# Overlapping the layer-norm front end and the shared expert: Pool takes early weight splits, tile search moves under the first matmuls, shared-expert buffers and banks are re-planned

A Trainium2 kernel in raw Bass, reviewed for correctness before it was run.

## The reference

~~~python
import numpy as np
import jax
import jax.numpy as jnp
def _softmax(x, axis=-1):
    return jax.nn.softmax(x, axis=axis)
def _gelu(x):
    return jax.nn.gelu(x, approximate=True)
def _silu(x):
    return jax.nn.silu(x)
def _sigmoid(x):
    return jax.nn.sigmoid(x)
def _layernorm(x, axis=-1, eps=1e-05):
    m = jnp.mean(x, axis=axis, keepdims=True)
    v = jnp.var(x, axis=axis, keepdims=True)
    return (x - m) / jnp.sqrt(v + eps)
def _scatter_add(tgt, idx, src, axis=0):
    return tgt.at[idx].add(src)
def _segment_sum(src, seg, n):
    return jax.ops.segment_sum(src, seg, n)
kernel_name = 'mk_gnn_ffn_d1_gnn_r16_9cabc9'
def setup_inputs(seed: int=0):
    np.random.seed(seed)
    _w = jnp.asarray
    def _rec_inputs():
        import jax
        import jax.numpy as jnp
        _gk = jax.random.key(seed)
        x = -0.0002117 + 1 * jax.random.normal(jax.random.fold_in(_gk, 1), (625, 1024), jnp.float32)
        _s = jax.random.randint(jax.random.fold_in(_gk, 2), (5000,), 0, 625, jnp.int32)
        _d = jax.random.randint(jax.random.fold_in(_gk, 3), (5000,), 0, 625, jnp.int32)
        _loop = jnp.arange(625, dtype=jnp.int32)
        src = jnp.concatenate([_s, _d, _loop])
        dst = jnp.concatenate([_d, _s, _loop])
        _o = jnp.argsort(dst, stable=True)
        src = src[_o]
        dst = dst[_o]
        return (x, src, dst)
    x, src, dst = _rec_inputs()
    def _L0_gnn_setup():
        import jax, jax.numpy as jnp
        import numpy as np
        N_NODES = 25000
        N_EDGES = 25000
        D = 1024
        def _sage_layer(h, edge_src, edge_dst, deg_inv, W_self, W_neigh, b):
            msg = h[edge_src]
            agg = jax.ops.segment_sum(msg, edge_dst, num_segments=h.shape[0])
            mean = agg * deg_inv[:, None]
            return h @ W_self + mean @ W_neigh + b
        key = jax.random.key(seed)
        ks = jax.random.split(key, 8)
        s = 1.0 / np.sqrt(D)
        return {'x': jax.random.normal(ks[0], (N_NODES, D), dtype=jnp.float32), 'edge_src': jax.random.randint(ks[1], (N_EDGES,), 0, N_NODES, dtype=jnp.int32), 'edge_dst': jax.random.randint(ks[2], (N_EDGES,), 0, N_NODES, dtype=jnp.int32), 'W_self0': jax.random.normal(ks[3], (D, D), dtype=jnp.float32) * s, 'W_neigh0': jax.random.normal(ks[4], (D, D), dtype=jnp.float32) * s, 'b0': jnp.zeros((D,), dtype=jnp.float32), 'W_self1': jax.random.normal(ks[5], (D, D), dtype=jnp.float32) * s, 'W_neigh1': jax.random.normal(ks[6], (D, D), dtype=jnp.float32) * s, 'b1': jnp.zeros((D,), dtype=jnp.float32)}
    _L0_gnn_all = _L0_gnn_setup()
    _L0_gnn_in = {k: v for k, v in _L0_gnn_all.items() if k in ('W_self0', 'W_neigh0', 'b0', 'W_self1', 'W_neigh1', 'b1')}
    del _L0_gnn_all
    def _L0_ffn_setup():
        import jax, jax.numpy as jnp
        import numpy as np
        HIDDEN_SIZE = 1024
        NUM_EXPERTS = 8
        MOE_INTERMEDIATE_SIZE = 1408
        NUM_EXPERTS_PER_TOK = 2
        SHARED_EXPERT_INTERMEDIATE_SIZE = 176
        B, T = (2, 1024)
        W_SCALE = 0.02
        key = jax.random.key(seed)
        ks = jax.random.split(key, 8)
        H, E, I, SI = (HIDDEN_SIZE, NUM_EXPERTS, MOE_INTERMEDIATE_SIZE, SHARED_EXPERT_INTERMEDIATE_SIZE)
        return {'x': jax.random.normal(ks[0], (B, T, H), jnp.float32), 'gate_w': jax.random.normal(ks[1], (E, H), jnp.float32) * W_SCALE, 'experts_gate_up': jax.random.normal(ks[2], (E, 2 * I, H), jnp.float32) * W_SCALE, 'experts_down': jax.random.normal(ks[3], (E, H, I), jnp.float32) * W_SCALE, 'shared_gate_w': jax.random.normal(ks[4], (SI, H), jnp.float32) * W_SCALE, 'shared_up_w': jax.random.normal(ks[5], (SI, H), jnp.float32) * W_SCALE, 'shared_down_w': jax.random.normal(ks[6], (H, SI), jnp.float32) * W_SCALE, 'shared_expert_gate_w': jax.random.normal(ks[7], (1, H), jnp.float32) * W_SCALE}
    _L0_ffn_all = _L0_ffn_setup()
    _L0_ffn_in = {k: v for k, v in _L0_ffn_all.items() if k in ('gate_w', 'experts_gate_up', 'experts_down', 'shared_gate_w', 'shared_up_w', 'shared_down_w', 'shared_expert_gate_w')}
    del _L0_ffn_all
    return {'x': x, 'src': src, 'dst': dst, 'L0_gnn_W_self0': _L0_gnn_in['W_self0'], 'L0_gnn_W_neigh0': _L0_gnn_in['W_neigh0'], 'L0_gnn_b0': _L0_gnn_in['b0'], 'L0_gnn_W_self1': _L0_gnn_in['W_self1'], 'L0_gnn_W_neigh1': _L0_gnn_in['W_neigh1'], 'L0_gnn_b1': _L0_gnn_in['b1'], 'L0_ffn_gate_w': _L0_ffn_in['gate_w'], 'L0_ffn_experts_gate_up': _L0_ffn_in['experts_gate_up'], 'L0_ffn_experts_down': _L0_ffn_in['experts_down'], 'L0_ffn_shared_gate_w': _L0_ffn_in['shared_gate_w'], 'L0_ffn_shared_up_w': _L0_ffn_in['shared_up_w'], 'L0_ffn_shared_down_w': _L0_ffn_in['shared_down_w'], 'L0_ffn_shared_expert_gate_w': _L0_ffn_in['shared_expert_gate_w']}
def reference(x, src, dst, L0_gnn_W_self0, L0_gnn_W_neigh0, L0_gnn_b0, L0_gnn_W_self1, L0_gnn_W_neigh1, L0_gnn_b1, L0_ffn_gate_w, L0_ffn_experts_gate_up, L0_ffn_experts_down, L0_ffn_shared_gate_w, L0_ffn_shared_up_w, L0_ffn_shared_down_w, L0_ffn_shared_expert_gate_w):
    import jax
    import jax.numpy as jnp
    def _L0_gnn_ref(x, edge_src, edge_dst, W_self0, W_neigh0, b0, W_self1, W_neigh1, b1):
        import jax, jax.numpy as jnp
        import numpy as np
        N_NODES = 25000
        N_EDGES = 25000
        D = 1024
        def _sage_layer(h, edge_src, edge_dst, deg_inv, W_self, W_neigh, b):
            msg = h[edge_src]
            agg = jax.ops.segment_sum(msg, edge_dst, num_segments=h.shape[0])
            mean = agg * deg_inv[:, None]
            return h @ W_self + mean @ W_neigh + b
        N = x.shape[0]
        deg = jax.ops.segment_sum(jnp.ones_like(edge_dst, dtype=x.dtype), edge_dst, num_segments=N)
        deg_inv = 1.0 / jnp.maximum(deg, 1.0)
        h = jax.nn.relu(_sage_layer(x, edge_src, edge_dst, deg_inv, W_self0, W_neigh0, b0))
        out = _sage_layer(h, edge_src, edge_dst, deg_inv, W_self1, W_neigh1, b1)
        return out
    def _L0_ffn_ref(x, gate_w, experts_gate_up, experts_down, shared_gate_w, shared_up_w, shared_down_w, shared_expert_gate_w):
        import jax, jax.numpy as jnp
        import numpy as np
        HIDDEN_SIZE = 1024
        NUM_EXPERTS = 8
        MOE_INTERMEDIATE_SIZE = 1408
        NUM_EXPERTS_PER_TOK = 2
        SHARED_EXPERT_INTERMEDIATE_SIZE = 176
        B, T = (2, 1024)
        W_SCALE = 0.02
        Bx, Tx, H = x.shape
        E = gate_w.shape[0]
        I = experts_down.shape[2]
        x_flat = x.reshape(Bx * Tx, H)
        logits = x_flat @ gate_w.T
        scores = jax.nn.softmax(logits, axis=-1)
        _, topk_ids = jax.lax.top_k(scores, NUM_EXPERTS_PER_TOK)
        in_topk = jax.nn.one_hot(topk_ids, E, dtype=x.dtype).sum(axis=1)
        w = scores * in_topk
        gu = jnp.einsum('nh,eih->nei', x_flat, experts_gate_up)
        g, u = (gu[..., :I], gu[..., I:])
        h = jax.nn.silu(g) * u
        expert_out = jnp.einsum('nei,ehi->neh', h, experts_down)
        out = jnp.einsum('neh,ne->nh', expert_out, w)
        shared = jax.nn.silu(x_flat @ shared_gate_w.T) * (x_flat @ shared_up_w.T) @ shared_down_w.T
        shared_weight = jax.nn.sigmoid(x_flat @ shared_expert_gate_w.T)
        out = out + shared_weight * shared
        return out.reshape(Bx, Tx, H)
    x = x + _L0_gnn_ref(_layernorm(x, axis=-1), src, dst, L0_gnn_W_self0, L0_gnn_W_neigh0, L0_gnn_b0, L0_gnn_W_self1, L0_gnn_W_neigh1, L0_gnn_b1)
    x = x + _L0_ffn_ref(_layernorm(x, axis=-1)[None], L0_ffn_gate_w, L0_ffn_experts_gate_up, L0_ffn_experts_down, L0_ffn_shared_gate_w, L0_ffn_shared_up_w, L0_ffn_shared_down_w, L0_ffn_shared_expert_gate_w)[0]
    return x
_drawn_inputs = setup_inputs
def setup_inputs(seed=0):
    import zlib
    import numpy as np
    out = dict(_drawn_inputs(seed))
    spreads = {'L0_gnn_b0': (0.0, 0.1), 'L0_gnn_b1': (0.0, 0.1)}
    factors = {'L0_ffn_shared_expert_gate_w': 22.479}
    for name, (base, spread) in spreads.items():
        noise = np.random.default_rng([zlib.crc32(name.encode()), seed]).standard_normal(out[name].shape)
        drawn = base * np.exp(spread * noise) if base else spread * noise
        out[name] = jnp.asarray(drawn.astype(out[name].dtype))
    for name, factor in factors.items():
        out[name] = (out[name] * factor).astype(out[name].dtype)
    return out
~~~

## The kernel before

This version passed the check below.

Parts that the change does not touch are left out, as marked.

~~~python
import numpy as np
import concourse.bass as bass
from concourse import mybir
from contextlib import ExitStack, contextmanager
F32 = mybir.dt.float32
F32R = mybir.dt.float32r
F16 = mybir.dt.float16
I32 = mybir.dt.int32
ALU = mybir.AluOpType
ACT = mybir.ActivationFunctionType
AX = mybir.AxisListType
N = 625
TP = 125
NT = 5
D = 1024
KC = 8
NE = 8
NEDGE = 10625
EC = NEDGE // TP
GE = 5
NG = EC // GE
RING = 15
HW = 314
IC = 11
NB = 5
YROWS = 2 * N + NB * 128
UNIT = 2048
NRAW = 4
NHL = 2
SW = 362
EPS = 1e-5
# ... lines 32 to 36 left out
class Engine:
# ... lines 38 to 44 left out
    def wait(self, *tokens):
        for sem, n in tokens:
            if n > self.seen.get(id(sem), 0):
                self.seen[id(sem)] = n
                self.ops.append(lambda e, s=sem, v=n: e.wait_ge(s, v))
    def run(self, fn):
        self.ops.append(fn)
    def do(self, fn, counter=None):
        c = counter or self.main
        c.n += c.step
        self.ops.append(lambda e, s=c.sem, k=c.step: fn(e).then_inc(s, k))
        return (c.sem, c.n)
    def then(self, fn):
        self.wait(self.do(fn))
    @contextmanager
# ... lines 60 to 82 left out
def build(nc, x, src, dst, b0, b1, wn0, ws0, wn1, ws1, sgu, sd, wgu, wd, out):
    ctx = ExitStack()
    with ctx:
        def sem(name):
            return ctx.enter_context(nc.semaphore(name))
        def sb(name, shape, dt):
            return ctx.enter_context(nc.sbuf_tensor(name, shape, dt))
# ... lines 90 to 149 left out
        def at(name, shape, dt, offset):
            return nc.alloc_sbuf_tensor_at(name, shape, dt, offset=base + offset)
        R1, R2, RA, XR, RX = 0, 40960, 81920, 107520, 128000
        hTh = at("hTh", [128, KC, 640], F32R, R1)
        hTl = at("hTl", [128, KC, 640], F32R, R1 + 20480)
        z2h = at("z2h", [128, NT, D], F32R, R1)
        z2l = at("z2l", [128, NT, D], F32R, R1 + 20480)
        x1 = at("x1", [128, NT, D], F32, R2)
        h1 = at("h1", [128, NT, D], F32, R2 + 20480)
        zh = at("zh", [128, KC, NT, 128], F32R, R2)
        zl = at("zl", [128, KC, NT, 128], F32R, R2 + 20480)
# ... lines 161 to 163 left out
        x2Tl = at("x2Tl", [128, KC, 640], F32R, R2 + 20480)
        ath = at("ath", [128, NT, 640], F32R, RA)
        atl = at("atl", [128, NT, 640], F32R, RA + 12800)
        an = at("an", [128, NT, 640], F32, XR)
        srci = at("srci", [128, EC], I32, XR + 16384)
        dsti = at("dsti", [128, EC], I32, XR + 16736)
        xres = at("xres", [128, NT, D], F32, XR)
        onehot = [at("ohA", [128, 10, 2, 640], F16, RA), at("ohB", [128, 4, 2, 640], F16, XR + 4096),
                  at("ohC", [128, 1, 2, 640], F16, RX)]
        ohs = [t[:, i, 0, :] for t, n in zip(onehot, (10, 4, 1)) for i in range(n)]
        ohd = [t[:, i, 1, :] for t, n in zip(onehot, (10, 4, 1)) for i in range(n)]
        r32 = [at(f"r32{i}", [128, 640], F32, RX + 2560 * i) for i in range(2)]
        b1t = at("b1t", [1, D], F32, RX + 5120)
        x2 = [at(f"x2{i}", [128, D], F32, RX + 4096 * i) for i in range(2)]
        hsTh = at("hsTh", [128, 2, 640], F32R, RA)
        hsTl = at("hsTl", [128, 2, 640], F32R, RA + 5120)
        hs = at("hs", [128, NT, 176], F32, RA + 10240)
        sg = [at(f"sg{i}", [128, 176], F32, RA + 13760 + 704 * i) for i in range(2)]
        Pm = at("Pm", [128, NT, 640], F16, R1 + 16384)
        gt = at("gt", [128, NT, NE, NE], F32, R1 + 35584)
        eq = at("eq", [128, NT, NE, NE], F32, R1 + 36864)
        XTh = at("XTh", [128, NB, KC, 128], F32R, R1)
        XTl = at("XTl", [128, NB, KC, 128], F32R, R1 + 20480)
        eTh = at("eTh", [128, NB, IC, 128], F32R, R2)
        eTl = at("eTl", [128, NB, IC, 128], F32R, R2 + 28160)
        Xg = [at(f"Xg{i}", [128, D], F32, 97280 + 4096 * i) for i in range(2)]
        yst = [at(f"yst{i}", [128, 512], F32, 107520 + 2048 * i) for i in range(3)]
# ... lines 191 to 193 left out
        gtl = at("gtl", [128, NT, NE, NE], F32, 107520)
        wh.append(at("wh2", [128, UNIT], F32R, 117760))
        wl.append(at("wl2", [128, UNIT], F32R, 125952))
        wh.append(at("wh3", [128, UNIT], F32R, R1))
        wl.append(at("wl3", [128, UNIT], F32R, R1 + 8192))
        acc = at("acc", [128, NT, D], F32, R1)
        ylo = at("ylo", [128, NT, D], F32, R1 + 20480)
        yhi = at("yhi", [128, NT, D], F32, R2)
        at("end", [128, 8], F32, RX + 9216)
        ps = ctx.enter_context(nc.psum_tensor("ps", [128, 4096], F32))
        def bank(k):
            return ps[:, 512 * k:512 * k + 512]
        x2d = nc.dram_tensor("x2d", [N, D], F32, kind="Internal").ap()
        yd = nc.dram_tensor("yd", [YROWS, D], F32, kind="Internal").ap()
        accd = nc.dram_tensor("accd", [N, D], F32, kind="Internal").ap()
        pe, act, dve, pool, sp = (Engine(sem(f"s_{n}"), k) for n, k in (
            ("pe", mybir.EngineType.PE), ("act", mybir.EngineType.Activation), ("dve", mybir.EngineType.DVE),
            ("pool", mybir.EngineType.Pool), ("sp", mybir.EngineType.SP)))
        def registers(eng, into, ap, top):
            eng.run(lambda e: into.extend(nc.values_load_multi_w_load_instructions(
                ap, engines=[eng.kind], min_val=0, max_val=top, bass_reorder=False)[1]))
# ... lines 215 to 226 left out
        U_SH = 16
        U_FF = 19
        for e in range(NE):
            units += [(wgu[e, c], 128, UNIT) for c in range(IC)]
            for half in range(2):
                units += [(wd[e, half, :, 2048 * d:min(2048 * d + 2048, 5632)], 128, min(2048, 5632 - 2048 * d))
                          for d in range(3)]
        raw_dma = [dma_counter(f"s_raw{i}") for i in range(NRAW)]
        loaded, conv_hi, conv_lo, unit_done = {}, {}, {}, {}
        next_conv = [0]
        t_accd, last_z2 = [], []
        def slot(u):
            if u == U_FF - 1:
                return 3
            return u % 2 if u < U_FF else (u - U_FF) % 3
        def lay_there(u):
            if u == U_FF - 1:
                return [last_z2[0]]
            if u == U_FF + 2:
                return [t_accd[0]]
            if u < U_FF + 2:
                last = u - 2 if u < U_FF else u - 3
            else:
                last = u - 3
            return [unit_done[last]] if last >= 0 else []
        def load(u):
            ap, p, n = units[u]
            if u >= NRAW:
                sp.wait(conv_hi[u - NRAW], conv_lo[u - NRAW])
            loaded[u] = sp.do(lambda e: e.dma_start(raw[u % NRAW][0:p, 0:n], ap), raw_dma[u % NRAW])
        def convert(u):
            if u >= len(units):
                return
            assert u == next_conv[0]
            next_conv[0] += 1
            load_ahead(u)
            _, p, n = units[u]
            r, h, l = raw[u % NRAW], wh[slot(u)], wl[slot(u)]
            act.wait(loaded[u])
            act.wait(*lay_there(u))
            dve.wait(*lay_there(u))
            conv_hi[u] = act.do(lambda e: e.activation(h[0:p, 0:n], r[0:p, 0:n], ACT.Copy))
            dve.wait(loaded[u], conv_hi[u])
            conv_lo[u] = dve.do(lambda e: e.tensor_tensor(l[0:p, 0:n], r[0:p, 0:n], h[0:p, 0:n].bitcast(F32),
                                                          ALU.subtract))
        next_load = [0]
        def load_ahead(u):
            while next_load[0] <= min(u + NRAW - 1, len(units) - 1):
                if next_load[0] >= NRAW and next_load[0] - NRAW not in conv_lo:
                    break
                load(next_load[0])
                next_load[0] += 1
        s_i, s_c, s_z = (dma_counter(n) for n in ("s_i", "s_c", "s_z"))
        t_x = [sp.do(lambda e, j=j: e.dma_start(x1[0:TP, j, :], x_t[:, j, :]), dma_counter(f"s_x{j}in"))
               for j in range(NT)]
        t_edges = act.do(lambda e: e.dma_start(srci[0:TP, :], src), s_i)
        t_edges = act.do(lambda e: e.dma_start(dsti[0:TP, :], dst), s_i)
        t_small = act.do(lambda e: e.dma_start(b0t[:, :], b0), s_c)
        t_mem = pool.do(lambda e: e.memset(ident[:, :], 0.0))
        pool.do(lambda e: e.memset(ones[:, :], 1.0))
        pool.do(lambda e: e.memset(ones16[:, :], 1.0))
        pool.do(lambda e: e.memset(tri[:, :], 1.0))
        pool.do(lambda e: e.memset(zero16[:, :], 0.0))
        pool.do(lambda e: e.memset(before[:, :, :], 1.0))
        pool.do(lambda e: e.iota(tokid[:, :], [[TP, NT]], base=0, channel_multiplier=1,
                                 allow_small_or_imprecise_dtypes=True))
        t_mem = pool.do(lambda e: e.iota(iota[:, :], [[1, 642]], base=0, channel_multiplier=0,
                                         allow_small_or_imprecise_dtypes=True))
        pool.wait(t_mem)
        pool.do(lambda e: e.affine_select(out=ident[:, :], in_=ident[:, :], compare_op=ALU.not_equal, fill=1.0,
                                          base=0, pattern=[[-1, 128]], channel_multiplier=1))
        pool.do(lambda e: e.affine_select(out=tri[:, :], in_=tri[:, :], compare_op=ALU.is_gt, fill=0.0,
                                          base=0, pattern=[[1, 128]], channel_multiplier=-1))
        t_const = pool.do(lambda e: e.affine_select(out=before[:, :, :], in_=before[:, :, :], compare_op=ALU.is_gt,
                                                    fill=0.0, base=0, pattern=[[1, NE], [-1, NE]],
                                                    channel_multiplier=0))
        def layer_norm_stats(src_ap, j):
            for half in range(2):
                half_stats(src_ap, j, half)
# ... lines 306 to 308 left out
        def layer_norm_deviation(j):
# ... lines 310 to 314 left out
            return t
        def layer_norm_apply(dst_ap, src_ap, j, t):
            dve.wait(t)
            dve.then(lambda e: e.reciprocal(rs[0:TP, j:j + 1], sd_[0:TP, j:j + 1]))
# ... lines 319 to 321 left out
        def split_from_psum(hi_ap, lo_ap, p_ap, ready, banks):
# ... lines 323 to 326 left out
            for k in banks:
                free[k] = (th, tl)
            return th, tl
        def turn(src_ap, j, hT, lT):
            for q in range(2):
                k = 6 + q
                pe.wait(*free[k])
                pe.wait(t_const)
                def mm(e, q=q, k=k):
                    for i in range(4):
                        r = e.transpose(bank(k)[:, TP * i:TP * i + TP], src_ap[:, 128 * (4 * q + i):128 * (4 * q + i) + 128],
                                        ident[0:TP, 0:TP])
                    return r
                t = pe.do(mm)
                o = (slice(None), slice(4 * q, 4 * q + 4), slice(TP * j, TP * j + TP))
                last = split_from_psum(hT[o], lT[o], bank(k)[:, 0:500].rearrange("p (a b) -> p a b", a=4), t, [k])
            return last
        load_ahead(0)
        pool.do(lambda e: e.iota(thr[:, :], [[128, 4]], base=128, channel_multiplier=0,
                                 allow_small_or_imprecise_dtypes=True))
        for t in onehot:
            t_pad = pool.do(lambda e, t=t: e.memset(t[:, :, 0, 626:HW * 2], 1.0))
        t_pad = pool.do(lambda e: e.memset(hTh[:, :, 625:640].bitcast(F32), 0.0))
        t_pad = pool.do(lambda e: e.memset(hTl[:, :, 625:640].bitcast(F32), 0.0))
        ts, th_ = [], []
        for j in range(NT):
            dve.wait(t_x[j])
            ts.append(layer_norm_stats(x1[0:TP, j, :], j))
            if j:
                th_.append(layer_norm_apply(h1[0:TP, j - 1, :], x1[0:TP, j - 1, :], j - 1, ts[j - 1]))
        th_.append(layer_norm_apply(h1[0:TP, NT - 1, :], x1[0:TP, NT - 1, :], NT - 1, ts[NT - 1]))
        for j in range(NT):
            pe.wait(th_[j])
            if j == 3:
                convert(0)
            t_hT = turn(h1[0:TP, j, :], j, hTh, hTl)
        convert(1)
        dve.wait(t_edges, t_const, t_pad)
        dve.do(lambda e: e.tensor_copy(srcf[0:TP, :], srci[0:TP, :]))
        dve.then(lambda e: e.tensor_copy(dstf[0:TP, :], dsti[0:TP, :]))
        grouped = dstf[0:TP, :].rearrange("p (g c) -> p g c", c=GE)
        dve.do(lambda e: e.tensor_reduce(first[0:TP, :], grouped, AX.X, ALU.min))
        t = dve.do(lambda e: e.tensor_reduce(last[0:TP, :], grouped, AX.X, ALU.max))
        pe.wait(t)
        def ends_of_groups(e):
            e.transpose(bank(5)[0:NG, 0:TP], first[0:TP, :], ident[0:TP, 0:TP])
            return e.transpose(bank(5)[0:NG, 128:128 + TP], last[0:TP, :], ident[0:TP, 0:TP])
        dve.wait(pe.do(ends_of_groups))
        dve.do(lambda e: e.tensor_reduce(ends[0:NG, 0:1], bank(5)[0:NG, 0:TP], AX.X, ALU.min))
        dve.then(lambda e: e.tensor_reduce(ends[0:NG, 1:2], bank(5)[0:NG, 128:128 + TP], AX.X, ALU.max))
        dve.then(lambda e: e.tensor_tensor(over[0:NG], ends[0:NG, :].unsqueeze(2).to_broadcast([NG, 2, 4]),
                                           thr[0:NG, :].unsqueeze(1).to_broadcast([NG, 2, 4]), ALU.is_ge))
        pe.wait(dve.do(lambda e: e.tensor_reduce(tiles[0:NG, :], over[0:NG], AX.X, ALU.add)))
        def row_of_tiles(e):
            e.transpose(bank(5)[0:1, 256:256 + NG], tiles[0:NG, 0:1], ident[0:NG, 0:NG])
            return e.transpose(bank(5)[0:1, 256 + NG:256 + 2 * NG], tiles[0:NG, 1:2], ident[0:NG, 0:NG])
        dve.wait(pe.do(row_of_tiles))
        t_win = dve.do(lambda e: e.tensor_copy(win[:, :], bank(5)[0:1, 256:256 + 2 * NG]))
        free[5] = (t_win,)
        oh_t, oh_read = {}, {}
        def one_hots(cs):
            for c in cs:
                if c >= RING:
                    dve.wait(oh_read[(c - RING) // GE])
                dve.do(lambda e, c=c: e.tensor_scalar(ohs[c % RING][0:TP, 0:626], iota[0:TP, 0:626],
                                                      srcf[0:TP, c:c + 1], None, ALU.is_equal))
                oh_t[c] = dve.do(lambda e, c=c: e.tensor_scalar(ohd[c % RING][0:TP, :], iota[0:TP, 0:640],
                                                                dstf[0:TP, c:c + 1], None, ALU.is_equal))
        def tokens_by_weights(u0, hT, lT, ready, evac, bias=None):
            pe.wait(*ready)
            for half in range(2):
                for kq in range(2):
                    u = u0 + 2 * half + kq
                    pe.wait(conv_hi[u], conv_lo[u])
                    for j in range(NT):
                        if kq == 0:
                            pe.wait(*free[j])
                        def mm(e, half=half, kq=kq, j=j, u=u):
                            if bias is not None and kq == 0:
                                e.matmul(bank(j)[0:TP, :], ones[0:1, 0:TP], bias[0:1, 512 * half:512 * half + 512],
                                         start=True, stop=False)
                            for i in range(4):
                                k = 4 * kq + i
                                a, b = hT[:, k, TP * j:TP * j + TP], lT[:, k, TP * j:TP * j + TP]
                                wv, wlv = (w[slot(u)][:, 512 * i:512 * i + 512] for w in (wh, wl))
                                first = k == 0 and bias is None
                                e.matmul(bank(j)[0:TP, :], a, wlv, start=first, stop=False)
                                e.matmul(bank(j)[0:TP, :], a, wv, start=False, stop=False)
                                r = e.matmul(bank(j)[0:TP, :], b, wv, start=False, stop=(k == KC - 1))
                            return r
                        t = pe.do(mm)
                        if kq == 1:
                            evac(half, j, t)
                    unit_done[u] = t
                    convert(u + 2)
                    if u < 4:
                        one_hots(range(RING * u // 4, RING * (u + 1) // 4))
        z_t = []
        def evac_z(half, j, t):
            z_t.extend(split_from_psum(zh[0:TP, 4 * half:4 * half + 4, j, :], zl[0:TP, 4 * half:4 * half + 4, j, :],
                                       bank(j)[0:TP, :].rearrange("p (a b) -> p a b", a=4), t, [j]))
        pe.wait(t_pad)
        tokens_by_weights(0, hTh, hTl, t_hT, evac_z)
        pool.wait(pool.do(lambda e: e.memset(xres[:, 0, :], 0.0)), unit_done[0])
        for i in range(10):
            t_zero = pool.do(lambda e, i=i: e.dma_start(yd[128 * i:128 * i + 128, :], xres[:, 0, :]), s_z)
        pe.wait(t_win)
        lowest_highest = []
        for n in range(2):
            registers(pe, lowest_highest, win[:, NG * n:NG * n + NG], NT - 1)
        for k in range(8):
            pe.wait(*free[k])
        def zero_banks(e):
            for k in range(7):
                r = e.matmul(bank(k), zero16[:, :], iota[:, 0:512], start=True, stop=False, skip_group_check=True)
            return r
        pe.do(zero_banks)
        def count(e, g, t):
            a0, a1 = 640 * t, 640 * t + 2 * HW
            for c in range(GE * g, GE * g + GE):
                a = a0
                while a < a1:
                    z = min(a1, (a // 512 + 1) * 512)
                    e.matmul(ps[:, a:z], ohd[c % RING][0:TP, 128 * t:128 * t + 128], ohs[c % RING][0:TP, a - a0:z - a0],
                             start=False, stop=False, skip_group_check=True)
                    a = z
        for g in range(NG):
            one_hots(range(max(RING, GE * g), max(RING, GE * g + GE)))
            pe.wait(oh_t[GE * g + GE - 1])
            for t in range(NT):
                with pe.branch(lambda g=g, t=t: lowest_highest[g] < t + 1):
                    with pe.branch(lambda g=g, t=t: lowest_highest[NG + g] > t - 1):
                        pe.run(lambda e, g=g, t=t: count(e, g, t))
            oh_read[g] = pe.do(lambda e: e.matmul(bank(7)[:, 0:128], zero16[:, :], iota[:, 0:128], start=True, stop=True))
# ... lines 461 to 475 left out
        def own(o):
            u = 4 + o // 2
            ka = 2 * (o % 2)
            pe.wait(conv_hi[u], conv_lo[u], *free[ka], *free[ka + 1])
            def mm(e):
                for k in range(KC):
# ... lines 482 to 517 left out
        for s, k in enumerate((4, 6, 2, 4, 6)):
            pe.wait(*free[k], *free[k + 1])
            def mm(e, s=s, k=k):
                for t in range(NT):
# ... lines 522 to 554 left out
        def neighbours(j, half):
            k = half
            pe.wait(*free[k])
            c = slice(512 * half, 512 * half + 512)
            def mm(e):
# ... lines 560 to 571 left out
        def norm_x2(j):
            t = layer_norm_deviation(j)
            if j >= 2:
                dve.wait(x2_sent[j - 2], x2_turned[j - 2])
            t = layer_norm_apply(x2[j % 2][0:TP, :], xres[0:TP, j, :], j, t)
            pool.wait(t)
            x2_sent[j] = pool.do(lambda e: e.dma_start(x2_t[:, j, :], x2[j % 2][0:TP, :]), s_x2[j % 2])
            return t
        def turn_x2(j, t):
            pe.wait(t)
            x2T_t[j] = turn(x2[j % 2][0:TP, :], j, x2Th, x2Tl)
            x2_turned[j] = pe.main.now()
        sh_t, lg_t, hs_t, hsT_t = {}, {}, {}, {}
        GB = (2, 3, 4, 5, 0)
        V = slice(0, TP)
        def shared_gate_up(j):
            k = GB[j]
            pe.wait(*x2T_t[j], *free[k])
            for u in (U_SH, U_SH + 1):
                pe.wait(conv_hi[u], conv_lo[u])
            def mm(e):
                o = bank(k)[V, 0:SW]
                for i in range(KC):
                    a_, b_ = (w[:, i, TP * j:TP * j + TP] for w in (x2Th, x2Tl))
                    s, c = slot(U_SH + i // 4), slice(SW * (i % 4), SW * (i % 4) + SW)
                    e.matmul(o, a_, wl[s][:, c], start=(i == 0), stop=False)
                    e.matmul(o, a_, wh[s][:, c], start=False, stop=False)
                    r = e.matmul(o, b_, wh[s][:, c], start=False, stop=(i == KC - 1))
                return r
            sh_t[j] = pe.do(mm)
            dve.wait(sh_t[j])
            lg_t[j] = dve.do(lambda e: e.tensor_copy(lg[V, j, :], bank(k)[V, 352:SW]))
        def shared_act(j):
            k = GB[j]
            act.wait(lg_t[j])
            if j >= 2:
                act.wait(hs_t[j - 2])
            t = act.do(lambda e: e.activation(sg[j % 2][V, :], bank(k)[V, 0:176], ACT.Silu))
            dve.wait(t)
            hs_t[j] = dve.do(lambda e: e.tensor_tensor(hs[V, j, :], sg[j % 2][V, :], bank(k)[V, 176:352], ALU.mult))
            free[k] = (hs_t[j],)
        def shared_turn(j, k):
            pe.wait(hs_t[j], *free[k])
            def mm(e):
                for c, n in ((0, 128), (1, 48)):
                    r = e.transpose(bank(k)[0:n, TP * c:TP * c + TP], hs[V, j, 128 * c:128 * c + n], ident[0:TP, 0:TP])
                return r
            t = pe.do(mm)
            act.wait(t)
            parts = [((slice(0, n), c, slice(TP * j, TP * j + TP)), bank(k)[0:n, TP * c:TP * c + TP])
                     for c, n in ((0, 128), (1, 48))]
            for o, p_ap in parts:
                th = act.do(lambda e, o=o, p_ap=p_ap: e.activation(hsTh[o], p_ap, ACT.Copy))
            dve.wait(t, th)
            for o, p_ap in parts:
                tl = dve.do(lambda e, o=o, p_ap=p_ap: e.tensor_tensor(hsTl[o], p_ap, hsTh[o].bitcast(F32),
                                                                      ALU.subtract))
            free[k] = (th, tl)
            hsT_t[j] = (th, tl)
        down_t = {}
        def shared_down(j):
            u = U_SH + 2
            pe.wait(conv_hi[u], conv_lo[u], *hsT_t[j])
            for half in range(2):
                k = 1 + (2 * j + half) % 4
                pe.wait(*free[k])
                def mm(e, half=half, k=k):
                    for c in range(2):
                        a_, b_ = (w[:, c, TP * j:TP * j + TP] for w in (hsTh, hsTl))
                        w0 = 1024 * c + 512 * half
                        wv, wlv = (w[slot(u)][:, w0:w0 + 512] for w in (wh, wl))
                        e.matmul(bank(k)[V, :], a_, wlv, start=(c == 0), stop=False)
                        e.matmul(bank(k)[V, :], a_, wv, start=False, stop=False)
                        r = e.matmul(bank(k)[V, :], b_, wv, start=False, stop=(c == 1))
                    return r
                down_t[j, half] = pe.do(mm)
        def shared_sum(j):
            for half in range(2):
                k = 1 + (2 * j + half) % 4
                c = slice(512 * half, 512 * half + 512)
                dve.wait(down_t[j, half])
                t = dve.do(lambda e, k=k, c=c: e.scalar_tensor_tensor(
                    out=xres[V, j, c], in0=bank(k)[V, :], scalar=sw[V, j:j + 1], in1=xres[V, j, c], op0=ALU.mult,
                    op1=ALU.add))
                free[k] = (t,)
            return t
        t_prev = None
        for j in range(NT):
            neighbours(j, 0)
# ... lines 661 to 664 left out
            if j == NT - 1:
                last_z2.append(pe.main.now())
            if j:
                shared_gate_up(j - 1)
        pool.wait(last_z2[0])
        pool.do(lambda e: e.memset(hsTh[:, 1, :].bitcast(F32), 0.0))
        t_hs0 = pool.do(lambda e: e.memset(hsTl[:, 1, :].bitcast(F32), 0.0))
        act.wait(t_hs0)
        dve.wait(t_hs0)
        turn_x2(NT - 1, t_prev)
        convert(U_SH + 2)
        for j in range(NT - 1):
            shared_act(j)
        shared_gate_up(NT - 1)
        unit_done[U_SH] = unit_done[U_SH + 1] = sh_t[NT - 1]
        dve.wait(lg_t[NT - 1])
        dve.then(lambda e: e.tensor_reduce(mx[V, :], lg[V, :, 0:NE], AX.X, ALU.max))
        dve.then(lambda e: e.tensor_tensor(lgm[V, :, :], lg[V, :, 0:NE], mx[V, :].unsqueeze(2).to_broadcast([TP, NT, NE]),
                                           ALU.subtract))
        act.wait(dve.main.now())
        t_ex = act.do(lambda e: e.activation(ex[V, :, :], lgm[V, :, :], ACT.Exp))
        t_eg = act.do(lambda e: e.activation(eg[V, :].unsqueeze(2), lg[V, :, 8:9], ACT.Exp, scale=-1.0))
        shared_turn(0, 6)
        shared_turn(1, 7)
        dve.wait(t_ex)
        dve.then(lambda e: e.tensor_reduce(sm[V, :], ex[V, :, :], AX.X, ALU.add))
        dve.then(lambda e: e.reciprocal(rsm[V, :], sm[V, :]))
        dve.then(lambda e: e.tensor_tensor(sc[V, :, :], ex[V, :, :], rsm[V, :].unsqueeze(2).to_broadcast([TP, NT, NE]),
                                           ALU.mult))
        S4 = [TP, NT, NE, NE]
        mine = sc[V, :, :].unsqueeze(3).to_broadcast(S4)
        other = sc[V, :, :].unsqueeze(2).to_broadcast(S4)
        below = before[V, :, :].unsqueeze(1).to_broadcast(S4)
        dve.do(lambda e: e.tensor_tensor(gt[V], other, mine, ALU.is_gt))
        dve.then(lambda e: e.tensor_tensor(eq[V], other, mine, ALU.is_equal))
        dve.then(lambda e: e.tensor_tensor(eq[V], eq[V], below, ALU.mult))
        dve.then(lambda e: e.tensor_tensor(gt[V], gt[V], eq[V], ALU.add))
        dve.then(lambda e: e.tensor_reduce(cnt[V], gt[V], AX.X, ALU.add))
        dve.do(lambda e: e.tensor_scalar(sel16[V], cnt[V], 1.5, None, ALU.is_lt))
        dve.then(lambda e: e.tensor_scalar(sel[V], cnt[V], 1.5, None, ALU.is_lt))
        t_sel = dve.main.now()
        shared_down(0)
        pe.wait(t_sel, *free[6])
        sel2d = sel16[V, :, :].rearrange("p j f -> p (j f)")
        def ranks(e):
            p, s = bank(6)[V, 0:40].rearrange("p (j f) -> p j f", j=NT), bank(6)[:, 64:72]
            e.matmul(bank(6)[V, 0:40], tri[V, 0:TP], sel2d, start=True, stop=False, skip_group_check=True)
            for j in range(NT - 1):
                e.matmul(p[:, j + 1:NT, :], ones16[V, 0:TP],
                         sel16[V, j, :].unsqueeze(1).to_broadcast([TP, NT - 1 - j, NE]), start=False,
                         stop=(j == NT - 2), skip_group_check=True)
            for j in range(NT):
                r = e.matmul(s, ones16[V, :], sel16[V, j, :], start=(j == 0), stop=(j == NT - 1), skip_group_check=True)
            return r
        t_rank = pe.do(ranks)
        shared_turn(2, 7)
        dve.wait(t_rank)
        ranked = bank(6)[V, 0:40].rearrange("p (j f) -> p j f", j=NT)
        dve.do(lambda e: e.scalar_tensor_tensor(out=posm[V], in0=ranked, scalar=1.0, in1=sel[V], op0=ALU.add,
                                                op1=ALU.mult))
        t_ne = dve.do(lambda e: e.tensor_copy(ne[:, :], bank(6)[:, 64:72]))
        dve.do(lambda e: e.tensor_copy(total[:, :], bank(6)[:, 64:72]))
        dve.then(lambda e: e.tensor_copy(pos[V], ranked))
        free[6] = (dve.main.now(),)
        mask_t, p_done, idx_t = {}, {}, {}
        def slot_mask(x_):
            P = Pl if x_ else Pm
            if x_ > 1:
                dve.wait(p_done[x_ - 1])
            for j in range(NT):
                mask_t[x_] = dve.do(lambda e, j=j: e.tensor_scalar(P[V, j, :], iota[V, 1:641], posm[V, j, x_:x_ + 1],
                                                                   None, ALU.is_equal))
        def slot_list(x_, k):
            P = Pl if x_ else Pm
            pe.wait(mask_t[x_], *free[k])
            def mm(e):
                for b in range(NB):
# ... lines 742 to 748 left out
            c = slice(NB * x_, NB * x_ + NB)
            idx_t[x_] = dve.do(lambda e: e.tensor_copy(idx[:, c], bank(k)[:, c]))
            free[k] = (idx_t[x_],)
        def load_counts(eng):
            eng.wait(t_ne)
            eng.regs = []
            registers(eng, eng.regs, ne[0:1, :], N)
        slot_mask(0)
        shared_down(1)
        slot_list(0, 5)
        for eng in (pe, act, dve, pool):
            load_counts(eng)
        dve.do(lambda e: e.tensor_tensor(stm[:, :, :], before[:, :, :],
                                         total[:, :].unsqueeze(1).to_broadcast([128, NE, NE]), ALU.mult))
        dve.wait(t_eg)
        dve.then(lambda e: e.tensor_scalar(eg[V, :], eg[V, :], 1.0, None, ALU.add))
        dve.then(lambda e: e.reciprocal(sw[V, :], eg[V, :]))
        shared_sum(0)
        shared_sum(1)
        shared_turn(3, 6)
        shared_act(NT - 1)
        shared_down(2)
        shared_down(3)
        shared_sum(2)
        shared_turn(4, 7)
        shared_sum(3)
        shared_down(4)
        convert(U_FF)
        t_shared = shared_sum(4)
        dve.do(lambda e: e.tensor_reduce(start[:, :], stm[:, :, :], AX.X, ALU.add))
        dve.wait(dve.main.now())
        t_start = dve.do(lambda e: e.tensor_copy(starti[:, :], start[:, :]))
        def places():
            dve.wait(p_done[1])
            dve.do(lambda e: e.tensor_tensor(wt[V], sc[V], sel[V], ALU.mult))
            dve.do(lambda e: e.tensor_tensor(rows[V], pos[V], start[V, :].unsqueeze(1).to_broadcast([TP, NT, NE]),
                                             ALU.add))
            dve.then(lambda e: e.tensor_tensor(gtl[V], sel[V, :, :].unsqueeze(2).to_broadcast(S4), below, ALU.mult))
            dve.then(lambda e: e.tensor_reduce(nlow[V], gtl[V], AX.X, ALU.add))
            dve.then(lambda e: e.scalar_tensor_tensor(out=hi_[V], in0=nlow[V], scalar=0.5, in1=sel[V], op0=ALU.is_gt,
                                                      op1=ALU.mult))
            dve.then(lambda e: e.tensor_tensor(lo_[V], sel[V], hi_[V], ALU.subtract))
            for n, (m, v) in enumerate(((lo_, wt), (hi_, wt), (lo_, rows), (hi_, rows))):
                dve.do(lambda e, n=n, m=m, v=v: e.tensor_tensor(pr[n][V], m[V], v[V], ALU.mult))
            dve.wait(dve.main.now())
            for n, r in enumerate((wlo, whi, rlo, rhi)):
                dve.then(lambda e, n=n, r=r: e.tensor_reduce(r[V, :], pr[n][V], AX.X, ALU.add))
            dve.do(lambda e: e.tensor_copy(ilo[V, :], rlo[V, :]))
            return dve.do(lambda e: e.tensor_copy(ihi[V, :], rhi[V, :]))
        first_row = []
        s_acc = dma_counter("s_acc")
        def counters(eng, name, step=1):
            return [eng.main if eng and b == 0 else Counter(sem(f"s_{name}{b}"), step) for b in range(NB)]
        c_pe, c_act, c_dve = counters(pe, "peb"), counters(act, "actb"), counters(dve, "dveb")
        x_pe, x_act, x_dve = counters(pe, "pex"), counters(act, "actx"), counters(dve, "dvex")
        gat = counters(None, "gat", 16)
        ywr = [counters(None, f"ywr{h}", 16) for h in range(2)]
        class Skips:
            def __init__(self, x_, eng, cs):
                self.n = [c.n for c in cs]
                self.cs = cs
                for b in range(1, NB):
                    eng.wait(cs[b].now())
                    eng.run(lambda e, b=b: self.emit(e, eng, x_, b))
            def end(self):
                self.total = [c.n - n for c, n in zip(self.cs, self.n)]
            def emit(self, e, eng, x_, b):
                with e.If(eng.regs[x_] < 128 * b + 1):
                    if self.cs[b].step == 16:
# ... lines 818 to 897 left out
        for x_ in range(NE):
# ... lines 899 to 901 left out
            for c in range(IC):
                u = u0 + c
                pe.wait(conv_hi[u], conv_lo[u])
                if u > U_FF:
                    convert(u + 2)
# ... lines 907 to 966 left out
            for half in range(2):
                for d in range(3):
                    u = u0 + IC + 3 * half + d
                    pe.wait(conv_hi[u], conv_lo[u])
                    convert(u + 2)
                    chunks = range(4 * d, min(4 * d + 4, IC))
# ... lines 973 to 1036 left out
def kernel(x, src, dst, L0_gnn_W_self0, L0_gnn_W_neigh0, L0_gnn_b0, L0_gnn_W_self1, L0_gnn_W_neigh1, L0_gnn_b1,
# ... lines 1038 to 1041 left out
    A = np.ascontiguousarray
# ... lines 1043 to 1069 left out
    aps = {n: nc.dram_tensor(n, a.shape, mybir.dt.from_np(a.dtype), kind="ExternalInput").ap()
           for n, a in arrays.items()}
    out = nc.dram_tensor("out", (N, D), F32, kind="ExternalOutput").ap()
# ... lines 1073 to 1076 left out
~~~

## The change

The change removes stalls at the start of the kernel and in the shared-expert section. Layer norm and transposes now alternate token tile by token tile, the low halves of the first two weight units are computed on Pool, and the search for edge-group tiles runs behind the first weight unit's matmuls. In the shared expert every token tile gets its own `sg` buffer, so the Silu activations run together ahead of the products. The down projections rotate over six PSUM banks, and the count registers are loaded by each engine only when it needs them.

~~~diff
--- before.py
+++ after.py
@@ -176,10 +176,10 @@
         b1t = at("b1t", [1, D], F32, RX + 5120)
         x2 = [at(f"x2{i}", [128, D], F32, RX + 4096 * i) for i in range(2)]
         hsTh = at("hsTh", [128, 2, 640], F32R, RA)
         hsTl = at("hsTl", [128, 2, 640], F32R, RA + 5120)
-        hs = at("hs", [128, NT, 176], F32, RA + 10240)
-        sg = [at(f"sg{i}", [128, 176], F32, RA + 13760 + 704 * i) for i in range(2)]
+        hs = at("hs", [128, NT, 176], F32, RA + 13760)
+        sg = at("sg", [128, NT, 176], F32, RA + 17280)
         Pm = at("Pm", [128, NT, 640], F16, R1 + 16384)
         gt = at("gt", [128, NT, NE, NE], F32, R1 + 35584)
         eq = at("eq", [128, NT, NE, NE], F32, R1 + 36864)
         XTh = at("XTh", [128, NB, KC, 128], F32R, R1)
@@ -253,9 +253,10 @@
             ap, p, n = units[u]
             if u >= NRAW:
                 sp.wait(conv_hi[u - NRAW], conv_lo[u - NRAW])
             loaded[u] = sp.do(lambda e: e.dma_start(raw[u % NRAW][0:p, 0:n], ap), raw_dma[u % NRAW])
-        def convert(u):
+        def convert(u, rest=None):
+            rest = rest or dve
             if u >= len(units):
                 return
             assert u == next_conv[0]
             next_conv[0] += 1
@@ -263,12 +264,12 @@
             _, p, n = units[u]
             r, h, l = raw[u % NRAW], wh[slot(u)], wl[slot(u)]
             act.wait(loaded[u])
             act.wait(*lay_there(u))
-            dve.wait(*lay_there(u))
+            rest.wait(*lay_there(u))
             conv_hi[u] = act.do(lambda e: e.activation(h[0:p, 0:n], r[0:p, 0:n], ACT.Copy))
-            dve.wait(loaded[u], conv_hi[u])
-            conv_lo[u] = dve.do(lambda e: e.tensor_tensor(l[0:p, 0:n], r[0:p, 0:n], h[0:p, 0:n].bitcast(F32),
+            rest.wait(loaded[u], conv_hi[u])
+            conv_lo[u] = rest.do(lambda e: e.tensor_tensor(l[0:p, 0:n], r[0:p, 0:n], h[0:p, 0:n].bitcast(F32),
                                                           ALU.subtract))
         next_load = [0]
         def load_ahead(u):
             while next_load[0] <= min(u + NRAW - 1, len(units) - 1):
@@ -347,43 +348,46 @@
         for t in onehot:
             t_pad = pool.do(lambda e, t=t: e.memset(t[:, :, 0, 626:HW * 2], 1.0))
         t_pad = pool.do(lambda e: e.memset(hTh[:, :, 625:640].bitcast(F32), 0.0))
         t_pad = pool.do(lambda e: e.memset(hTl[:, :, 625:640].bitcast(F32), 0.0))
-        ts, th_ = [], []
-        for j in range(NT):
-            dve.wait(t_x[j])
-            ts.append(layer_norm_stats(x1[0:TP, j, :], j))
+        t_norm = None
+        for j in range(NT + 1):
+            if j < NT:
+                dve.wait(t_x[j])
+                t_dev = layer_norm_stats(x1[0:TP, j, :], j)
             if j:
-                th_.append(layer_norm_apply(h1[0:TP, j - 1, :], x1[0:TP, j - 1, :], j - 1, ts[j - 1]))
-        th_.append(layer_norm_apply(h1[0:TP, NT - 1, :], x1[0:TP, NT - 1, :], NT - 1, ts[NT - 1]))
-        for j in range(NT):
-            pe.wait(th_[j])
+                pe.wait(t_norm)
+                t_hT = turn(h1[0:TP, j - 1, :], j - 1, hTh, hTl)
+            if j < NT:
+                t_norm = layer_norm_apply(h1[0:TP, j, :], x1[0:TP, j, :], j, t_dev)
             if j == 3:
-                convert(0)
-            t_hT = turn(h1[0:TP, j, :], j, hTh, hTl)
-        convert(1)
-        dve.wait(t_edges, t_const, t_pad)
-        dve.do(lambda e: e.tensor_copy(srcf[0:TP, :], srci[0:TP, :]))
-        dve.then(lambda e: e.tensor_copy(dstf[0:TP, :], dsti[0:TP, :]))
-        grouped = dstf[0:TP, :].rearrange("p (g c) -> p g c", c=GE)
-        dve.do(lambda e: e.tensor_reduce(first[0:TP, :], grouped, AX.X, ALU.min))
-        t = dve.do(lambda e: e.tensor_reduce(last[0:TP, :], grouped, AX.X, ALU.max))
-        pe.wait(t)
-        def ends_of_groups(e):
-            e.transpose(bank(5)[0:NG, 0:TP], first[0:TP, :], ident[0:TP, 0:TP])
-            return e.transpose(bank(5)[0:NG, 128:128 + TP], last[0:TP, :], ident[0:TP, 0:TP])
-        dve.wait(pe.do(ends_of_groups))
-        dve.do(lambda e: e.tensor_reduce(ends[0:NG, 0:1], bank(5)[0:NG, 0:TP], AX.X, ALU.min))
-        dve.then(lambda e: e.tensor_reduce(ends[0:NG, 1:2], bank(5)[0:NG, 128:128 + TP], AX.X, ALU.max))
-        dve.then(lambda e: e.tensor_tensor(over[0:NG], ends[0:NG, :].unsqueeze(2).to_broadcast([NG, 2, 4]),
-                                           thr[0:NG, :].unsqueeze(1).to_broadcast([NG, 2, 4]), ALU.is_ge))
-        pe.wait(dve.do(lambda e: e.tensor_reduce(tiles[0:NG, :], over[0:NG], AX.X, ALU.add)))
-        def row_of_tiles(e):
-            e.transpose(bank(5)[0:1, 256:256 + NG], tiles[0:NG, 0:1], ident[0:NG, 0:NG])
-            return e.transpose(bank(5)[0:1, 256 + NG:256 + 2 * NG], tiles[0:NG, 1:2], ident[0:NG, 0:NG])
-        dve.wait(pe.do(row_of_tiles))
-        t_win = dve.do(lambda e: e.tensor_copy(win[:, :], bank(5)[0:1, 256:256 + 2 * NG]))
-        free[5] = (t_win,)
+                convert(0, pool)
+        convert(1, pool)
+        t_win = []
+        def find_tiles():
+            dve.wait(t_edges, t_const, t_pad)
+            dve.do(lambda e: e.tensor_copy(srcf[0:TP, :], srci[0:TP, :]))
+            dve.then(lambda e: e.tensor_copy(dstf[0:TP, :], dsti[0:TP, :]))
+            grouped = dstf[0:TP, :].rearrange("p (g c) -> p g c", c=GE)
+            dve.do(lambda e: e.tensor_reduce(first[0:TP, :], grouped, AX.X, ALU.min))
+            t = dve.do(lambda e: e.tensor_reduce(last[0:TP, :], grouped, AX.X, ALU.max))
+            pe.wait(t)
+            def ends_of_groups(e):
+                e.transpose(bank(5)[0:NG, 0:TP], first[0:TP, :], ident[0:TP, 0:TP])
+                return e.transpose(bank(5)[0:NG, 128:128 + TP], last[0:TP, :], ident[0:TP, 0:TP])
+            dve.wait(pe.do(ends_of_groups))
+            dve.do(lambda e: e.tensor_reduce(ends[0:NG, 0:1], bank(5)[0:NG, 0:TP], AX.X, ALU.min))
+            dve.then(lambda e: e.tensor_reduce(ends[0:NG, 1:2], bank(5)[0:NG, 128:128 + TP], AX.X, ALU.max))
+            dve.then(lambda e: e.tensor_tensor(over[0:NG], ends[0:NG, :].unsqueeze(2).to_broadcast([NG, 2, 4]),
+                                               thr[0:NG, :].unsqueeze(1).to_broadcast([NG, 2, 4]), ALU.is_ge))
+            pe.wait(dve.do(lambda e: e.tensor_reduce(tiles[0:NG, :], over[0:NG], AX.X, ALU.add)))
+            def row_of_tiles(e):
+                e.transpose(bank(5)[0:1, 256:256 + NG], tiles[0:NG, 0:1], ident[0:NG, 0:NG])
+                return e.transpose(bank(5)[0:1, 256 + NG:256 + 2 * NG], tiles[0:NG, 1:2], ident[0:NG, 0:NG])
+            dve.wait(pe.do(row_of_tiles))
+            t = dve.do(lambda e: e.tensor_copy(win[:, :], bank(5)[0:1, 256:256 + 2 * NG]))
+            free[5] = (t,)
+            return t
         oh_t, oh_read = {}, {}
         def one_hots(cs):
             for c in cs:
                 if c >= RING:
@@ -418,8 +422,10 @@
                         if kq == 1:
                             evac(half, j, t)
                     unit_done[u] = t
                     convert(u + 2)
+                    if u == 0:
+                        t_win.append(find_tiles())
                     if u < 4:
                         one_hots(range(RING * u // 4, RING * (u + 1) // 4))
         z_t = []
         def evac_z(half, j, t):
@@ -429,9 +435,9 @@
         tokens_by_weights(0, hTh, hTl, t_hT, evac_z)
         pool.wait(pool.do(lambda e: e.memset(xres[:, 0, :], 0.0)), unit_done[0])
         for i in range(10):
             t_zero = pool.do(lambda e, i=i: e.dma_start(yd[128 * i:128 * i + 128, :], xres[:, 0, :]), s_z)
-        pe.wait(t_win)
+        pe.wait(*t_win)
         lowest_highest = []
         for n in range(2):
             registers(pe, lowest_highest, win[:, NG * n:NG * n + NG], NT - 1)
         for k in range(8):
@@ -600,16 +606,16 @@
                 return r
             sh_t[j] = pe.do(mm)
             dve.wait(sh_t[j])
             lg_t[j] = dve.do(lambda e: e.tensor_copy(lg[V, j, :], bank(k)[V, 352:SW]))
-        def shared_act(j):
+        silu_t = {}
+        def shared_silu(j):
+            act.wait(lg_t[j])
+            silu_t[j] = act.do(lambda e: e.activation(sg[V, j, :], bank(GB[j])[V, 0:176], ACT.Silu))
+        def shared_product(j):
             k = GB[j]
-            act.wait(lg_t[j])
-            if j >= 2:
-                act.wait(hs_t[j - 2])
-            t = act.do(lambda e: e.activation(sg[j % 2][V, :], bank(k)[V, 0:176], ACT.Silu))
-            dve.wait(t)
-            hs_t[j] = dve.do(lambda e: e.tensor_tensor(hs[V, j, :], sg[j % 2][V, :], bank(k)[V, 176:352], ALU.mult))
+            dve.wait(silu_t[j])
+            hs_t[j] = dve.do(lambda e: e.tensor_tensor(hs[V, j, :], sg[V, j, :], bank(k)[V, 176:352], ALU.mult))
             free[k] = (hs_t[j],)
         def shared_turn(j, k):
             pe.wait(hs_t[j], *free[k])
             def mm(e):
@@ -628,13 +634,14 @@
                                                                       ALU.subtract))
             free[k] = (th, tl)
             hsT_t[j] = (th, tl)
         down_t = {}
+        DOWN = ((1, 2), (3, 4), (5, 0), (1, 2), (3, 4))
         def shared_down(j):
             u = U_SH + 2
             pe.wait(conv_hi[u], conv_lo[u], *hsT_t[j])
             for half in range(2):
-                k = 1 + (2 * j + half) % 4
+                k = DOWN[j][half]
                 pe.wait(*free[k])
                 def mm(e, half=half, k=k):
                     for c in range(2):
                         a_, b_ = (w[:, c, TP * j:TP * j + TP] for w in (hsTh, hsTl))
@@ -646,9 +653,9 @@
                     return r
                 down_t[j, half] = pe.do(mm)
         def shared_sum(j):
             for half in range(2):
-                k = 1 + (2 * j + half) % 4
+                k = DOWN[j][half]
                 c = slice(512 * half, 512 * half + 512)
                 dve.wait(down_t[j, half])
                 t = dve.do(lambda e, k=k, c=c: e.scalar_tensor_tensor(
                     out=xres[V, j, c], in0=bank(k)[V, :], scalar=sw[V, j:j + 1], in1=xres[V, j, c], op0=ALU.mult,
@@ -673,9 +680,11 @@
         dve.wait(t_hs0)
         turn_x2(NT - 1, t_prev)
         convert(U_SH + 2)
         for j in range(NT - 1):
-            shared_act(j)
+            shared_silu(j)
+        for j in range(NT - 1):
+            shared_product(j)
         shared_gate_up(NT - 1)
         unit_done[U_SH] = unit_done[U_SH + 1] = sh_t[NT - 1]
         dve.wait(lg_t[NT - 1])
         dve.then(lambda e: e.tensor_reduce(mx[V, :], lg[V, :, 0:NE], AX.X, ALU.max))
@@ -683,8 +692,9 @@
                                            ALU.subtract))
         act.wait(dve.main.now())
         t_ex = act.do(lambda e: e.activation(ex[V, :, :], lgm[V, :, :], ACT.Exp))
         t_eg = act.do(lambda e: e.activation(eg[V, :].unsqueeze(2), lg[V, :, 8:9], ACT.Exp, scale=-1.0))
+        shared_silu(NT - 1)
         shared_turn(0, 6)
         shared_turn(1, 7)
         dve.wait(t_ex)
         dve.then(lambda e: e.tensor_reduce(sm[V, :], ex[V, :, :], AX.X, ALU.add))
@@ -716,9 +726,11 @@
             for j in range(NT):
                 r = e.matmul(s, ones16[V, :], sel16[V, j, :], start=(j == 0), stop=(j == NT - 1), skip_group_check=True)
             return r
         t_rank = pe.do(ranks)
+        shared_product(NT - 1)
         shared_turn(2, 7)
+        shared_turn(3, 7)
         dve.wait(t_rank)
         ranked = bank(6)[V, 0:40].rearrange("p (j f) -> p j f", j=NT)
         dve.do(lambda e: e.scalar_tensor_tensor(out=posm[V], in0=ranked, scalar=1.0, in1=sel[V], op0=ALU.add,
                                                 op1=ALU.mult))
@@ -754,28 +766,28 @@
             eng.regs = []
             registers(eng, eng.regs, ne[0:1, :], N)
         slot_mask(0)
         shared_down(1)
-        slot_list(0, 5)
-        for eng in (pe, act, dve, pool):
-            load_counts(eng)
-        dve.do(lambda e: e.tensor_tensor(stm[:, :, :], before[:, :, :],
-                                         total[:, :].unsqueeze(1).to_broadcast([128, NE, NE]), ALU.mult))
+        slot_list(0, 6)
+        load_counts(pool)
+        shared_down(2)
+        shared_turn(4, 7)
         dve.wait(t_eg)
         dve.then(lambda e: e.tensor_scalar(eg[V, :], eg[V, :], 1.0, None, ALU.add))
         dve.then(lambda e: e.reciprocal(sw[V, :], eg[V, :]))
         shared_sum(0)
         shared_sum(1)
-        shared_turn(3, 6)
-        shared_act(NT - 1)
-        shared_down(2)
         shared_down(3)
         shared_sum(2)
-        shared_turn(4, 7)
+        convert(U_FF)
+        shared_down(4)
+        load_counts(act)
+        load_counts(pe)
         shared_sum(3)
-        shared_down(4)
-        convert(U_FF)
         t_shared = shared_sum(4)
+        load_counts(dve)
+        dve.then(lambda e: e.tensor_tensor(stm[:, :, :], before[:, :, :],
+                                           total[:, :].unsqueeze(1).to_broadcast([128, NE, NE]), ALU.mult))
         dve.do(lambda e: e.tensor_reduce(start[:, :], stm[:, :, :], AX.X, ALU.add))
         dve.wait(dve.main.now())
         t_start = dve.do(lambda e: e.tensor_copy(starti[:, :], start[:, :]))
         def places():
~~~

## The check

The check is the build for the chip, then a run in the instruction-level simulator with its race detector on. The run must end, and the outputs must be finite and agree with the reference within bounds. The ways it can end:

A. it passes
B. a data race: two accesses to the same memory (SBUF, PSUM or DRAM) that nothing orders, a PSUM bank conflict among them
C. a semaphore race: a wait that different increments can meet, or an increment or clear that is not ordered with a wait and can change what the wait sees
D. deadlock or hang: instructions wait on each other for ever, whether the build finds the cycle, the simulator stops, or the run times out
E. NaN or inf turns up in an output or on the way
F. wrong values: finite, but they differ from the reference by more than the check allows
G. a read of memory that was never written or still holds another tile's data, or an access out of bounds
H. the build refuses the kernel: no space, an operand or instruction that the hardware rules do not allow, or a check of the builder such as low-precision accumulation
I. the chip stops the program with an error

## The review, before the run

**Deadlock and counts.** Every wait takes a token that already exists when the wait is emitted, so emission order is a valid execution order. `t_win` is filled at `u == 0`, before `pe.wait(*t_win)`. `hsT_t[3]` and `hsT_t[4]` exist before `shared_down(3)` and `shared_down(4)`. `convert(U_FF)` needs `unit_done[16]`, which is already set. No cycle is visible.

**Layer norm.** At trip j the order is stats(j), turn(j-1), apply(j). `pe.wait(t_norm)` covers `h1` of tile j-1, and `turn` waits on `free[6]` and `free[7]`. The old order already needed statistics kept per j. Safe.

**Pool conversion.** `rest.wait(loaded[u], conv_hi[u])` orders the inputs. PE and the raw-buffer reload both wait on `conv_lo`. Unit 2 overwrites slot 0 only after `unit_done[0]`. All operands are in SBUF, so the Trainium skill's rule that GpSimd cannot touch PSUM (GPSIMD Engine Reference) is kept. A float32r output from Pool is new here, a small build risk.

**find_tiles.** It uses bank 5 while banks 0–4 hold open groups, so no zero region is shared. `srci` and `dsti` start at XR+16384, clear of `ohB` (ends XR+14336) and of the zeroed `xres[:, 0, :]`.

**PSUM in the shared section.**
- Gate-up uses banks 2, 3, 4, 5, 0.
- Down 0 uses (1,2) and down 1 uses (3,4), after the products free 2, 3 and 4; bank 1 is freed by the last add in `neighbours`.
- Down 2 uses (5,0), freed by `hs_t[3]` and `hs_t[4]`.
- Down 3 waits for sum 0 and down 4 for sum 1.
- `slot_list(0, 6)` waits on `free[6]`, set after `posm`, `ne`, `total` and `pos` were read.
- Silu waits on `lg_t`, and the product waits on `silu_t`, so ACT and DVE never share a bank at once.

All safe.

**SBUF layout, the least trusted place.** Offsets from RA:
- old `hs` 10240–13760, old `sg` 13760–15168
- new `hs` 13760–17280, new `sg` 17280–20800
- `Xg0` at 97280 is RA+15360–19456; `Xg1` is 19456–23552

The old buffers ended 192 bytes below `Xg0`. The new ones lie across both gather buffers. Tile 4 of `hs` is RA+16576–17280, wholly inside `Xg0`.

Writes to `hs` and `sg` are safe against the old `atl` data, because ACT and DVE wait on `t_hs0`, which follows `last_z2`.

The question is the first expert gather into `Xg0`. Its natural dependencies are the index list `idx_t[0]`, the counts (`load_counts(pool)`, emitted right after `slot_list(0, 6)`), and the stored `x2`. Through `idx_t[0]` it follows `shared_product(4)`, so all `sg` reads are finished. It also follows `shared_turn(0)` to `shared_turn(3)`, which precede the list on PE.

`shared_turn(4, 7)` is emitted after the list and after `shared_down(2)`. Its transposes read `hs[V, 4, ...]` on PE, and nothing in `idx_t[0]` covers them. Pool may therefore start the gather DMA into those bytes while PE still has to read them. The old layout needed no such edge, and the diff adds none.

The gather code itself is not shown. A Pool wait on `t_shared` or `t_start` before the first gather would close the hole. `load_counts(pool)` staying early while the other three engines' loads move late suggests that the gather is meant to start early. `first_row = []` is also not filled where it is declared. Keeping `hs` at RA+10240 and letting only `sg` cross `Xg0` would have been safe.

**Numerics.** The same operations run in another order, with no new accumulation. `stm` now uses `dve.then`, so `start` reads finished data.

A 0.31, B 0.55, C 0.02, D 0.02, E 0.01, F 0.03, G 0.01, H 0.04, I 0.01

Forecast: B

## The result

The version failed with a data race.

~~~text
RaceCondition: Single-core race (core 0)
WRITE(Xg0_86) without proper synchronization with prior op READ(hs_77) which is PE instruction #2054, but this WRITE is only synchronized with PE instructions through #2041. The current op is SDMA packets on SWDGE queue 0 (qPoolDynamic) engines 0,1,2,3,4,5,6,7,8,9,10,11,12,13,14,15 (#15 on engine 0).
Prior Instruction I-19543 :  PE Matmult wait:S[s_act]>=97 out=[dt.float32@ps_set+3584:[[4096, 128], [1, 125]]] in=[dt.float32@ident_set:[[128, 125], [1, 125]], dt.float32@hs_77_set+704:[[880, 125], [1, 128]]] start_tensor_calc=True stop_tensor_calc=True is_transpose=True tile_size=(128, 128) tile_position=(0, 0) 
Current Instruction I-13305 :  PL DMACopy out=[dt.float32@Xg0_86_set:[[1024, 128], [1, 1024]]] in=[dt.float32@x2d_set:[[1024, 625], [1, 1024]], dt.int32@idx_set:[[40, 128], [1, 1]], R[Pool_last_index_13303]] queue=qPoolDynamic mode=Copy oob_is_err=True cce_op=AluOpType.bypass single_packet=False ant_dge_precooked=False  update:S[s_gat0]+=16
~~~

## The repair

A later version passed the same check. Against the failing version:

~~~diff
--- before.py
+++ after.py
@@ -171,20 +171,20 @@
         onehot = [at("ohA", [128, 10, 2, 640], F16, RA), at("ohB", [128, 4, 2, 640], F16, XR + 4096),
                   at("ohC", [128, 1, 2, 640], F16, RX)]
         ohs = [t[:, i, 0, :] for t, n in zip(onehot, (10, 4, 1)) for i in range(n)]
         ohd = [t[:, i, 1, :] for t, n in zip(onehot, (10, 4, 1)) for i in range(n)]
         r32 = [at(f"r32{i}", [128, 640], F32, RX + 2560 * i) for i in range(2)]
         b1t = at("b1t", [1, D], F32, RX + 5120)
         x2 = [at(f"x2{i}", [128, D], F32, RX + 4096 * i) for i in range(2)]
         hsTh = at("hsTh", [128, 2, 640], F32R, RA)
         hsTl = at("hsTl", [128, 2, 640], F32R, RA + 5120)
-        hs = at("hs", [128, NT, 176], F32, RA + 13760)
-        sg = at("sg", [128, NT, 176], F32, RA + 17280)
+        hs = at("hs", [128, NT, 176], F32, RA + 10240)
+        sg = at("sg", [128, NT, 176], F32, R1 + 24576)
         Pm = at("Pm", [128, NT, 640], F16, R1 + 16384)
         gt = at("gt", [128, NT, NE, NE], F32, R1 + 35584)
         eq = at("eq", [128, NT, NE, NE], F32, R1 + 36864)
         XTh = at("XTh", [128, NB, KC, 128], F32R, R1)
         XTl = at("XTl", [128, NB, KC, 128], F32R, R1 + 20480)
         eTh = at("eTh", [128, NB, IC, 128], F32R, R2)
         eTl = at("eTl", [128, NB, IC, 128], F32R, R2 + 28160)
         Xg = [at(f"Xg{i}", [128, D], F32, 97280 + 4096 * i) for i in range(2)]
         yst = [at(f"yst{i}", [128, 512], F32, 107520 + 2048 * i) for i in range(3)]
~~~

## Why

**The overlap.** The fault is a layout change whose old ordering no longer suffices:

`hs = at("hs", [128, NT, 176], F32, RA + 13760)`

RA is 81920 (offsets here count from `base`), so `hs` now covers 95680 to 99200 in each partition. `Xg` is placed by `97280 + 4096 * i`, so `Xg[0]` covers 97280 to 101376. One tile of `hs` is 176 × 4 = 704 bytes. Tile 4 starts at 95680 + 4 × 704 = 98496 and ends at 99200, wholly inside `Xg[0]`. Before the change `hs` ended at 95680, below the gather buffer, so no order between the two was needed.

**The read.** The message names `hs_77_set+704`. In fp32 elements that is 4 × 176, the start of tile 4. The output `ps_set+3584` is 7 × 512, column 0 of bank 7. This is the first transpose of `shared_turn(4, 7)`, for the 128-column chunk.

**The write.** It is a DMA on the Pool queue into `Xg0_86`. Its offsets come from column 0 of `idx`, and it updates `s_gat0`. By those names it is the gather for block 0 of expert 0.

**The missing edge.** On PE the code order is:

1. `slot_list(0, 6)`
2. `shared_down(2)`
3. `shared_turn(4, 7)`

`load_counts(pool)` stands after the list and emits nothing on PE. `shared_down(2)` issues two halves of two chunks of three matmuls, 12 in all. If #2041 is the last matmul of the list, these are #2042 to #2053, and the first transpose of tile 4 is #2054. Those are exactly the two numbers in the message. So what Pool knows of PE fits the chain list, `idx_t[0]`, gather, which stops 12 matmuls short of the transpose. The gather may overwrite tile 4 while PE still has to read it. Tiles 0 to 3 are turned before the list and are covered.

The same diff moves `shared_turn(3, 7)` ahead of the list but leaves tile 4's turn behind it. In the old code tile 4's turn also came after the list, and that did no harm because the bytes were separate.

**The repair.** The decisive line is `hs = at("hs", [128, NT, 176], F32, RA + 10240)`. It puts `hs` back at 92160 to 95680, 1600 bytes below `Xg[0]`. The two accesses then touch different memory, so this is a cure and not a silencing.

The other line moves `sg` to `R1 + 24576`, that is 24576 to 28096. Placed directly after `hs`, its five tiles would reach RA+17280 and cross `Xg[0]`. The message does not concern `sg`. Its last read, in `shared_product(4)`, is emitted on DVE before the copy that yields `idx_t[0]`. Its new place lies in the range of `z2l` and `XTl`, and the later version passed with it.

No other line of the schedule changes in the repair. The Pool conversions, `find_tiles`, the bank rotation `DOWN` and the later count loads therefore all stand in a version that passes.

**Not settled.** The gather's own waits are among the lines left out. That its ordering comes through `idx_t[0]` is inferred from the instruction count. Whether `sg` alone could have stayed across the gather buffers was not run. The detector reports a missing order; it does not show that wrong bytes were read.

## On a chip

Yes, it could do harm. The Trainium skill's architecture overview says that engines run independently and that unsynchronised access to the same memory is a real hazard, and the detector finds no order between tile 4's first transpose and the gather. If the gather lands first, the shared expert's result for tokens 500 to 624 can be computed from gathered rows; how often that would happen is not shown.

## The review in hindsight

The forecast was right, and so was the pair of accesses. The deciding step was to turn the new offsets into byte ranges against `Xg`, giving "Tile 4 of `hs` is RA+16576–17280, wholly inside `Xg0`". It then asked which PE work the gather's index list covers: "Its transposes read `hs[V, 4, ...]` on PE, and nothing in `idx_t[0]` covers them." The message names that read and that buffer.

The review kept 0.31 for a pass and noted that the gather code is not shown. That is a fair reserve: a wait there on `t_shared` or `t_start` would have closed the hole.

One remark went further than its evidence. "Keeping `hs` at RA+10240 and letting only `sg` cross `Xg0` would have been safe" fits the printed order of the `sg` reads, but no run shows it. The repair moved `sg` away from the gather buffers altogether.

## What to carry to other kernels

When a hand-placed buffer grows or moves, turn every offset into an absolute byte range and list the earlier and later buffers that now share it. For each new overlap, find the last reads and writes of the old data on each engine and the semaphore chain that the first writer of the new data actually waits on. A chain taken through one engine covers that engine's work only up to the token, so work emitted a few instructions later is not ordered by that chain. Disjoint addresses may have been the only protection in the old layout.
